# Graph attention, relational graph convolution and GCN layers with layer norms

A Trainium2 kernel in raw Bass, and a series of changes to it. Each change is traced through the code, then its result is given.

The kernel handles 1250 nodes in ten tiles of up to 128 rows and sorts the edges into 90 units of four 128-edge tiles. Each engine has its own instruction stream in one `nc.Block()`, and only semaphores order the streams; `arena` views and eight PSUM banks are reused by hand. After a layer norm and two attention layers, the Tensor engine multiplies the features by each relation's weights in two halves of 384 columns, and the products go to `y_dram`. GpSimd gathers one product row per edge into `graw`, the rows are split into high and low parts, the Tensor engine sums them through one-hot matrices, and the Vector engine adds the sums to `hs`; the first half's gathers run beside the second half's products. The closing graph convolution is interleaved by `PIECES` and `FINAL`, and a last layer norm writes `out`.

## The inputs

The reference program's inputs, by name, type and shape:

~~~text
x: float32 [1250, 768]
src: int32 [41250]
dst: int32 [41250]
edge_type_34: int32 [41250]
L0_gnn_norm_g: float32 [768]
L0_gnn_norm_b: float32 [768]
L0_gnn_W1: float32 [768, 768]
L0_gnn_a_src1: float32 [4, 192]
L0_gnn_a_dst1: float32 [4, 192]
L0_gnn_b1: float32 [768]
L0_gnn_W2: float32 [768, 192]
L0_gnn_a_src2: float32 [2, 96]
L0_gnn_a_dst2: float32 [2, 96]
L0_gnn_b2: float32 [192]
L0_gnn_Wu: float32 [960, 768]
L0_gnn_bu: float32 [768]
L1_gnn_W_rel: float32 [34, 768, 768]
L1_gnn_W_root: float32 [768, 768]
L1_gnn_b_rgcn: float32 [768]
L1_gnn_W_gcn: float32 [768, 768]
L1_gnn_b_gcn: float32 [768]
~~~

## The kernel

This version passes the check below. Parts that the changes do not touch are left out, as marked.

~~~python
from contextlib import ExitStack
import concourse.bass as bass
from concourse import mybir
ALU = mybir.AluOpType
ACT = mybir.ActivationFunctionType
AX = mybir.AxisListType
F32, F32R, F16, BF16, I32 = (mybir.dt.float32, mybir.dt.float32r, mybir.dt.float16,
                             mybir.dt.bfloat16, mybir.dt.int32)
ABSMAX = bass.bass_isa.ReduceOp.absmax
P = 128
def cdiv(a, b):
    return -(-a // b)
def program(nc, x, src, dst, etype, norm_g, norm_b, W1, a_src1, a_dst1, b1, W2, a_src2, a_dst2, b2,
            Wu, bu, W_rel, W_root, b_rgcn, W_gcn, b_gcn, out):
    N, D = x.shape
    E = src.shape[0]
    R = W_rel.shape[0]
    H1, C1 = a_src1.shape
    H2, C2 = a_src2.shape
    D2 = H2 * C2
    NT = cdiv(N, P)
    KT = D // P
    LAST = N - (NT - 1) * P
    EPS, SLOPE, BIG = 1e-5, 0.2, 1e30
    XBITS = 10
    XSCALE = float(1 << XBITS)
    def rows(n):
        return LAST if n == NT - 1 else P
    EP = max(p for p in range(1, P + 1) if E % p == 0)
    EC = E // EP
    UT = 4
    UE = UT * P
    UNITS = (E + NT * UE) // UE
    ET = UNITS * UT
    CW = N + R
    BANK = 512
    CBANKS = [(a, min(a + BANK, CW)) for a in range(0, CW, BANK)]
    NBANKS = [(a, min(a + BANK, N)) for a in range(0, N, BANK)]
    HALVES = 2
    CH = D // HALVES
    ctx = ExitStack()
    with ctx:
        def sb(name, shape, dt):
            return ctx.enter_context(nc.sbuf_tensor(name, shape, dt))
        def sem(name):
            return ctx.enter_context(nc.semaphore(name))
        bank = [ctx.enter_context(nc.psum_tensor(f"bank{i}", [P, BANK], F32)) for i in range(8)]
# ... lines 48 to 52 left out
        VSIZE = 22656
        arena = sb("arena", [P, (V0 + VSIZE) // 4], F32)
        def view(at, shape, dt=F32, parts=P):
            n = 1
            for s in shape:
                n *= s
            size = n * (2 if dt in (F16, BF16) else 4)
            assert at % 4 == 0 and size % 4 == 0 and at + size <= V0 + VSIZE, (at, size)
            v = arena[0:parts, at // 4:(at + size) // 4]
            if dt != F32:
                v = v.bitcast(dt)
            if len(shape) == 2:
                v = v.rearrange("p (a b) -> p a b", a=shape[0])
            elif len(shape) == 3:
                v = v.rearrange("p (a b c) -> p a b c", a=shape[0], b=shape[1])
            return v
# ... lines 69 to 71 left out
        iota = sb("iota", [P, N], F16)
        zeros = sb("zeros", [P, P], F16)
        src_s = sb("src_s", [P, ET], F32)
        dst_s = sb("dst_s", [P, ET], F32)
        typ_s = sb("typ_s", [P, ET], F32)
        w_s = typ_s
        idx_y = sb("idx_y", [P, ET], I32)
        idx_w = sb("idx_w", [P, ET], I32)
        unit_bucket = sb("unit_bucket", [P, UNITS], I32)
        row_a = sb("row_a", [P, D], F32)
        w_now = sb("w_now", [P, UT], F32)
        idx_now = sb("idx_now", [P, 2, UT], I32)
        gcol = sb("gcol", [P, KT], F32)
        bcol = sb("bcol", [P, KT], F32)
        s1 = sb("s1", [P, NT, 2 * H1], F32)
        s2 = sb("s2", [P, NT, 2 * H2], F32)
        mx = sb("mx", [P, NT, H1], F32)
        zz = sb("zz", [P, NT, H1], F32)
# ... lines 90 to 111 left out
        y_dram = [nc.dram_tensor(f"y_half{q}", (R * N, CH), F32, kind="Internal").ap() for q in range(HALVES)]
        w_dram = nc.dram_tensor("rel_inv_dram", (NT * P * R, 1), F32, kind="Internal").ap()
        credit_dram = nc.dram_tensor("credit_dram", (4, 16), F32, kind="Internal").ap()
        x1_dram = nc.dram_tensor("x1_dram", (N, D), F32, kind="Internal").ap()
# ... lines 116 to 134 left out
        TILE = 5000
# ... lines 136 to 149 left out
        NL = 15
# ... lines 151 to 154 left out
        DU = 3
# ... lines 156 to 171 left out
        XB = len(xt)
# ... lines 173 to 176 left out
        XH = view(H0, [KT, N], F16)
        XL = view(H0 + KT * N * 2, [KT, N], F16)
        WB = KT * CH * 4
# ... lines 180 to 188 left out
        HK = KT // HALVES
        uT = view(A0 + 2 * WB, [HK, N])
        share = view(H0, [NT, D])
        afterV = M0 + NT * D * 4
        ot = [view(afterV + i * D * 4, [D]) for i in range(2)]
        x1t = [view(afterV + (2 + i) * D * 4, [D]) for i in range(2)]
        assert HK * N * 4 <= 2 * WB and NT * D * 4 <= M0 - H0 and afterV + 4 * D * 4 <= V0 + VSIZE
        assert A0 + 4 * WB + 8 * CH * 4 <= B0 and UT * CH * 4 == 2 * D * 4
        assert M0 + NT * D * 4 + UT * CH * 4 <= V0 + VSIZE and M0 + (KT + 1) * D * 4 + D * 4 <= V0 + VSIZE
        idx_loaded, x_loaded, w1_loaded, w2_loaded, vec_loaded = (sem(n) for n in (
            "idx_loaded", "x_loaded", "w1_loaded", "w2_loaded", "vec_loaded"))
        const_ready = sem("const_ready")
        pool_seq, dve_seq = sem("pool_seq"), sem("dve_seq")
# ... lines 202 to 230 left out
            def acc(g, b, r, lo=0, hi=None):
                at = (b % g.per) * (g.C + 1)
                return bank[b // g.per][0:r, at + lo:at + (g.C + 1 if hi is None else hi)]
# ... lines 234 to 248 left out
        root_psum, root_added = sem("root_psum"), sem("root_added")
        y_stored = [sem(f"y_stored{i}") for i in range(4)]
        edge_w = sem("edge_w")
        w_loaded_now = [sem(f"w_loaded_now{t}") for t in range(UT)]
        idx_copied = sem("idx_copied")
        g_loaded = [sem(f"g_loaded{i}") for i in range(2 * UT)]
        e_hi, e_lo, e_sum, e_added = sem("e_hi"), sem("e_lo"), sem("e_sum"), sem("e_added")
        wg_loaded, scaled, uT_psum, uT_ready, share_psum, share_ready = (sem(n) for n in (
            "wg_loaded", "scaled", "uT_psum", "uT_ready", "share_psum", "share_ready"))
        x1_added, rest_added = sem("x1_added"), sem("rest_added")
        x1_loaded = [sem("x1_loaded0"), sem("x1_loaded1")]
        gcn_psum, o_var, o_std, o_ready = sem("gcn_psum"), sem("o_var"), sem("o_std"), sem("o_ready")
        out_stored = [sem("out_stored0"), sem("out_stored1")]
        SORT_PARTS = 11
        SORT_STEPS = EC // NL // SORT_PARTS
        H_BANK, HB = 3, 3
        H_EARLY = 7
        H_FIRST = 16
        H_ORDER = ([(n, 0) for n in range(H_EARLY)] + [(n, 1) for n in range(H_EARLY)]
                   + [(n, q) for n in range(H_EARLY, NT) for q in range(HALVES)])
        assert SORT_PARTS * SORT_STEPS * NL == EC
        def h_with(m):
            left = NT * HALVES - H_FIRST
            return range(H_FIRST + left * m // SORT_PARTS, H_FIRST + left * (m + 1) // SORT_PARTS)
        PAIRS = R // 2
        STEPS = HALVES * (R + 1)
        RB = 5
        SUMS = 5
        YB = 4
        PER = cdiv(UNITS, 2 * (PAIRS - 2))
        AGG_PAIRS = UNITS // (2 * PER)
        SPLIT_AT = [1, 4, 7][:PER]
        UNIT_AT = [3, 6, 9][:PER]
        assert R % 2 == 0 and UNITS == AGG_PAIRS * 2 * PER and UNITS % 2 == 0 and AGG_PAIRS <= PAIRS - 2
        assert NT % RB == 0 and 2 * NT % YB == 0 and R * NT % YB == 0
        W_EARLY = NT - 3
        PARTS = NT // 2
        ROOT_AT = [1, 3, 5, 7]
        ROOTS = len(ROOT_AT)
        PART = 2 * ROOTS
        assert HALVES == 2 and NT % 2 == 0
        SUM_GROUPS = [(g, k) for g in range(len(NBANKS)) for k in range(HK)]
        UB = 3
        PIECES = []
        for j, (g, k) in enumerate(SUM_GROUPS):
            if NBANKS[g][1] - NBANKS[g][0] == BANK:
                PIECES += [("sums", j, range(0, NT // 2)), ("sums", j, range(NT // 2, NT))]
            else:
                PIECES += [("sums", j, range(0, NT))]
        PIECES += [("share", n, None) for n in range(NT)]
        sums_of = lambda n: HK * (n * P // BANK + 1)
        FINAL, ahead = [], 1
        for j in range(len(SUM_GROUPS)):
            FINAL.append(("sums", j))
            n = sum(kind == "share" for kind, _ in FINAL)
            if n < NT and sums_of(n) + ahead <= j + 1:
                FINAL.append(("share", n))
        FINAL += [("share", n) for n in range(sum(kind == "share" for kind, _ in FINAL), NT)]
        REST = UNITS - PARTS * PART
        assert REST == 2 * len(PIECES)
        CHAIN = 5
        def step(q, i, j):
            return i * 2 + (q * R + j)
        def wuse(q, i, j):
            return i + (q * PAIRS + 1)
        def yslot(j, n):
            return (j * NT + n) % YB
        def yuse(q, i, j, n):
            return i * (2 * NT // YB) + (q * R * NT // YB + (j * NT + n) // YB)
        def unit(q, i, m, c):
            return i * m + (c + q * UNITS), c % 2, i * (m // 2) + (c // 2 + q * (UNITS // 2))
        class Count:
            def __init__(self, s):
                self.s, self.n = s, 0
            def add(self, ins, k=1):
                self.n += k
                ins.then_inc(self.s, k)
                return self.n
        block = ctx.enter_context(nc.Block())
        @block.sync
        def _(sp):
# ... lines 330 to 332 left out
            sp.dma_start(xs[:, 0:NT - 1, :], x[0:full, :].rearrange("(n p) d -> p n d", p=P)).then_inc(x_loaded, 16)
            sp.dma_start(xs[0:LAST, NT - 1, :], x[full:N, :]).then_inc(x_loaded, 16)
            sp.dma_start(W1s[:, :, 0:D], W1.rearrange("(k p) o -> p k o", p=P)).then_inc(w1_loaded, 16)
            sp.dma_start(row_a[:, :], b1.partition_broadcast(P)).then_inc(row_loaded, 16)
            sp.wait_ge(counts_ready, 1)
            sp.dma_start(W2s[:, :, 0:D2], W2.rearrange("(k p) o -> p k o", p=P)).then_inc(w2_loaded, 16)
            for t, v in ((a_src2, a2s), (a_dst2, a2d)):
                sp.dma_start(v, t.rearrange("h c -> (h c)").partition_broadcast(P)).then_inc(a2_loaded, 16)
            sp.dma_start(b2row, b2.partition_broadcast(P)).then_inc(a2_loaded, 16)
            sp.wait_ge(rel_inv_ready, 1)
            sp.dma_start(w_dram.rearrange("(b p r) one -> p b (r one)", b=NT, p=P), rel_inv[:, :, :])\
                .then_inc(rel_inv_stored, 16)
# ... lines 345 to 371 left out
            for m in range(NT - XB, NT):
                sp.wait_ge(x1_ready, m + 1)
                sp.dma_start(x1_dram[m * P:m * P + rows(m), :], yt[m % 2][0:rows(m), :]).then_inc(x1_stored[m % 2], 16)
            for i in range(2):
                sp.wait_ge(x1_stored[i], 16 * len(range(i, NT, 2)))
            sp.dma_start(row_a[:, :], b_gcn.partition_broadcast(P)).then_inc(row_loaded, 16)
            for n in range(NT):
                sp.dma_start(hs[:, n, :], b_rgcn.partition_broadcast(P)).then_inc(hs_set, 16)
# ... lines 380 to 393 left out
                    sp.wait_ge(w_lo_ready, step(q, PAIRS - 1, j) + 1)
                    load(q + 1, 0, j)
                    store(q, PAIRS - 1, j)
            sp.wait_ge(w_lo_ready, STEPS)
            sp.dma_start(Wg, W_gcn.rearrange("(k p) o -> p k o", p=P)).then_inc(wg_loaded, 16)
            for n in range(NT):
                if n >= 2:
                    sp.wait_ge(rest_added, n - 1)
                sp.dma_start(x1t[n % 2][0:rows(n), :], x1_dram[n * P:n * P + rows(n), :]).then_inc(x1_loaded[n % 2], 16)
            for n in range(NT):
                sp.wait_ge(o_ready, n + 1)
                sp.dma_start(out[n * P:n * P + rows(n), :], ot[n % 2][0:rows(n), :]).then_inc(out_stored[n % 2], 16)
            for i in range(2):
                sp.wait_ge(out_stored[i], 16 * len(range(i, NT, 2)))
        @block.gpsimd
        def _(pool):
            n = Count(pool_seq)
            nc.gpsimd.iota(iota_i, pattern=[[1, N]], base=0, channel_multiplier=0).then_inc(iota_ready, 1)
            nc.gpsimd.memset(ones[:, :], 1.0).then_inc(const_ready, 1)
            nc.gpsimd.memset(zeros[:, :], 0.0).then_inc(const_ready, 1)
            nc.gpsimd.memset(epsc[:, :], EPS).then_inc(const_ready, 1)
            nc.gpsimd.memset(s1[:, :, :], 0.0).then_inc(const_ready, 1)
            nc.gpsimd.memset(s2[:, :, :], 0.0).then_inc(const_ready, 1)
            n.add(nc.gpsimd.memset(ident[:, :], 0.0))
            n.add(nc.gpsimd.memset(tri[:, :], 1.0))
            pool.wait_ge(pool_seq, 2)
            nc.gpsimd.affine_select(out=ident[:, :], in_=ident[:, :], compare_op=ALU.not_equal, fill=1.0, base=0,
                                    pattern=[[-1, P]], channel_multiplier=1).then_inc(const_ready, 1)
            nc.gpsimd.affine_select(out=tri[:, :], in_=tri[:, :], compare_op=ALU.is_gt, fill=0.0, base=0,
                                    pattern=[[1, P]], channel_multiplier=-1).then_inc(const_ready, 1)
            pool.wait_ge(xnT_psum, len(NBANKS) * KT)
            nc.gpsimd.memset(h1a[:, :, :, C1:C1 + 1], 1.0).then_inc(h_ones, 1)
            with pool.Fori(0, EC // NL) as i:
                for k in range(NL):
                    c = i * NL + k
                    pool.wait_ge(oh_lane, c + 1)
                    nc.gpsimd.tensor_tensor(oh_l[0:EP, k, 3, :], oh_l[0:EP, k, 0, :],
                                            typ_f[:, bass.ds(c, 1)].broadcast_to([EP, P]), ALU.mult).then_inc(oh_types, 1)
            pool.wait_ge(sorted_ready, 3)
            with pool.Fori(0, UNITS // DU) as i:
                for j in range(DU):
                    u = i * DU + j
                    pool.wait_ge(cnt_psum, u * len(CBANKS) + 1)
                    off = oh_d[:, j * UT:(j + 1) * UT, :]
                    nc.gpsimd.tensor_tensor(off, iota[:, 0:P].unsqueeze(1).broadcast_to([P, UT, P]),
                                            dst_s[:, bass.ds(u * UT, UT)].unsqueeze(2).broadcast_to([P, UT, P]),
                                            ALU.subtract).then_inc(cnt_diff, 1)
                    pool.wait_ge(cnt_diff, u + 1)
                    nc.gpsimd.tensor_tensor(off, off, off, ALU.mult).then_inc(cnt_square, 1)
            pool.wait_ge(o1T_psum, len(NBANKS) * KT)
            nc.gpsimd.memset(h2[:, :, :, C2:C2 + 1], 1.0).then_inc(h_ones, 1)
            def largest(q, i, j):
                c = slice(j, j + 1)
                pool.wait_ge(w_max, step(q, i, j) + 1)
                pool.nop(nofuse=True)
                nc.gpsimd.partition_all_reduce(wgm[:, c], wabs[:, c], P, ABSMAX).then_inc(w_gmax, 1)
            def weigh(u):
                nc.gpsimd.tensor_copy(idx_now[:, 0, :], idx_w[:, bass.ds(u * UT, UT)]).then_inc(idx_copied, 1)
                pool.wait_ge(idx_copied, u + 1)
                pool.nop(nofuse=True)
                for t in range(UT):
                    nc.gpsimd.indirect_dma_start(
                        out=w_now[:, t:t + 1], out_offset=None, in_=w_dram,
                        in_offset=bass.IndirectOffsetOnAxis(ap=idx_now[:, 0, t:t + 1], axis=0)).then_inc(w_loaded_now[t], 16)
                for t in range(UT):
                    pool.wait_ge(w_loaded_now[t], (u + 1) * 16)
                nc.gpsimd.tensor_copy(w_s[:, bass.ds(u * UT, UT)], w_now[:, :]).then_inc(edge_w, 1)
                pool.wait_ge(edge_w, u + 1)
            def gather(q, i, m, c):
                V, place, _ = unit(q, i, m, c)
                pool.wait_ge(e_hi, V * UT + UT)
                nc.gpsimd.tensor_copy(idx_now[:, place, :], idx_y[:, bass.ds((i * m + c) * UT, UT)]).then_inc(idx_copied, 1)
                pool.wait_ge(idx_copied, V + 1 + UNITS)
                for t in range(UT):
                    pool.wait_ge(e_lo, V * UT + t + 1)
                    pool.nop(nofuse=True)
                    nc.gpsimd.indirect_dma_start(
                        out=graw[place * UT + t], out_offset=None, in_=y_dram[q],
                        in_offset=bass.IndirectOffsetOnAxis(ap=idx_now[:, place, t:t + 1], axis=0))\
                        .then_inc(g_loaded[place * UT + t], 16)
            def stored(q):
                for i in range(YB):
                    pool.wait_ge(y_stored[i], 16 * ((q + 1) * R * NT // YB + 1))
            largest(0, 0, 0)
            largest(0, 0, 1)
            for q in range(HALVES):
                if q:
                    stored(q - 1)
                else:
                    pool.wait_ge(rel_inv_stored, 16)
                with pool.Fori(0, AGG_PAIRS) as i:
                    for j in range(2):
                        for k in range(PER):
                            if q:
                                gather(q - 1, i, 2 * PER, j * PER + k)
# ... lines 489 to 491 left out
                with pool.Fori(AGG_PAIRS, PAIRS - 1) as i:
                    for j in range(2):
                        largest(q, i + 1, j)
                for j in range(2):
                    largest(q + 1, 0, j)
            stored(HALVES - 1)
            with pool.Fori(0, UNITS // 2) as i:
                gather(HALVES - 1, i, 2, 0)
                gather(HALVES - 1, i, 2, 1)
            pool.wait_ge(row_loaded, 48)
            for n in range(NT):
                r = rows(n)
                pool.wait_ge(x1_loaded[n % 2], 16 * (n // 2 + 1))
                pool.wait_ge(share_ready, n + 1)
                nc.gpsimd.tensor_tensor(share[0:r, n, :], share[0:r, n, :], x1t[n % 2][0:r, :], ALU.add).then_inc(x1_added, 1)
                pool.wait_ge(x1_added, n + 1)
                nc.gpsimd.tensor_tensor(share[0:r, n, :], share[0:r, n, :], row_a[0:r, :], ALU.add).then_inc(rest_added, 1)
        @block.scalar
        def _(act):
            col = lambda v: v.rearrange("(k p) -> p k", p=P)
            with nc.allow_non_contiguous_dma(reason="short vectors, a few hundred elements"):
                act.dma_start(gcol[:, :], col(norm_g)).then_inc(vec_loaded, 16)
                act.dma_start(bcol[:, :], col(norm_b)).then_inc(vec_loaded, 16)
# ... lines 515 to 517 left out
            act.wait_ge(var_ready, NT)
            nc.scalar.activation(sd[:, :], mv[:, :, 1], ACT.Sqrt, bias=epsc[:, 0:1]).then_inc(std_ready, 1)
            act.wait_ge(vec_loaded, 64)
            for g in range(len(NBANKS)):
                a, b = NBANKS[g]
                for k in range(KT):
                    act.wait_ge(xnT_psum, g * KT + k + 1)
                    nc.scalar.activation(xnT[:, k, a:b], bank[(g * KT + k) % 6][:, 0:b - a], ACT.Identity,
                                         bias=bcol[:, k:k + 1], scale=gcol[:, k:k + 1]).then_inc(xnT_ready, 1)
            act.wait_ge(const_ready, 7)
            hh = H1 // HALVES
# ... lines 529 to 559 left out
            def dst_onehot(i, c):
                act.wait_ge(cnt_square, i * DU + (c + 1))
                off = oh_d[:, c % DU * UT:(c % DU + 1) * UT, :]
                nc.scalar.activation(off, off, ACT.Relu, bias=ones[:, 0:1], scale=-1.0).then_inc(cnt_dst, 1)
# ... lines 564 to 710 left out
            act.wait_ge(deg_ready, 1)
            nc.scalar.activation(dsq[:, :], deg[:, :], ACT.Sqrt).then_inc(deg_sqrt, 1)
            def sums_out(q, j):
                g, k = SUM_GROUPS[j]
                a, b = NBANKS[g]
                act.wait_ge(uT_psum, q * len(SUM_GROUPS) + j + 1)
                nc.scalar.copy(uT[:, k, a:b], bank[j % UB][:, 0:b - a]).then_inc(uT_ready, 1)
            def share_out(n):
                r = rows(n)
                act.wait_ge(share_psum, n + 1)
                for q in range(HALVES):
                    ins = nc.scalar.activation(share[0:r, n, q * CH:(q + 1) * CH], bank[3 + q][0:r, 0:CH], ACT.Copy,
                                               scale=dinv[0:r, n:n + 1])
                ins.then_inc(share_ready, 1)
            def piece_out(m):
                kind, j, cs = PIECES[m]
                if kind == "share":
                    share_out(j)
                elif cs[-1] == NT - 1:
                    sums_out(0, j)
# ... lines 731 to 733 left out
            for m in range(len(PIECES)):
                edge_high(HALVES - 1, 0, 2, PARTS * PART + 2 * m)
                edge_high(HALVES - 1, 0, 2, PARTS * PART + 2 * m + 1)
                if m:
                    piece_out(m - 1)
            piece_out(len(PIECES) - 1)
            for kind, j in FINAL:
                if kind == "sums":
                    sums_out(1, j)
                else:
                    act.wait_ge(o_var, j + 1)
                    nc.scalar.activation(sd[0:rows(j), j:j + 1], rstd[0:rows(j), j:j + 1], ACT.Sqrt).then_inc(o_std, 1)
        @block.vector
        def _(dve):
            seq = Count(dve_seq)
            def after(ins):
                dve.wait_ge(dve_seq, seq.add(ins))
            dve.wait_ge(iota_ready, 1)
# ... lines 752 to 820 left out
                    if k % 3 == 0:
                        nc.vector.tensor_scalar(oh_l[0:EP, k, 1, :], iota[0:EP, 0:P], lane_f[:, at], src_f[:, at],
                                                ALU.is_equal, ALU.mult)
                    nc.vector.tensor_scalar(oh_t[0:EP, k, :], iota[0:EP, 0:ET], tile_f[:, at], None,
                                            ALU.is_equal).then_inc(oh_ready, 1)
            dve.wait_ge(sorted_ready, 3)
            nc.vector.scalar_tensor_tensor(idx_y[:, :], typ_s[:, :], float(N), src_s[:, :], ALU.mult, ALU.add)
            after(nc.vector.scalar_tensor_tensor(bt_f, bt_f, float(P), dst_s[:, :], ALU.mult, ALU.add))
            after(nc.vector.scalar_tensor_tensor(bt_f, bt_f, float(R), typ_s[:, :], ALU.mult, ALU.add))
            after(nc.vector.tensor_scalar(idx_w[:, :], bt_f, 0.0, None, ALU.max))
            with dve.Fori(0, UNITS // 2) as i:
                for j in range(2):
                    u = i * 2 + j
# ... lines 834 to 852 left out
            after(nc.vector.tensor_scalar(rel_inv[:, :, :], counts[:, :, N:CW], 1.0, None, ALU.max))
            nc.vector.reciprocal(rel_inv[:, :, :], rel_inv[:, :, :]).then_inc(rel_inv_ready, 1)
            dve.wait_ge(h_ready, NT * HALVES)
            for b in range(NT):
# ... lines 857 to 864 left out
            def gat(g):
                nd = [0]
                def spread(colv):
                    if nd[0]:
                        dve.wait_ge(g.bc_psum, nd[0])
                    nd[0] += 1
                    nc.vector.tensor_tensor(diag, ident[:, :].unsqueeze(1).broadcast_to([P, NT, P]),
                                            colv.unsqueeze(2).broadcast_to([P, NT, P]), ALU.mult).then_inc(g.diag, 1)
# ... lines 873 to 896 left out
                def minus(i):
                    h, c = divmod(i, NT)
                    r = rows(c)
                    if c == 0:
                        dve.wait_ge(g.bc, g.H + 2 * h + 2)
                    dve.wait_ge(g.lk, i + 1)
                    nc.vector.scalar_tensor_tensor(ring[i % 4][0:r, :], bcL[0:r, :], g.s[0:r, c, h:h + 1],
                                                   ring[i % 4][0:r, :], ALU.add, ALU.max).then_inc(g.t, 1)
                def normalise(h):
                    dve.wait_ge(g.pv, NT * (h + 1))
                    for k in range(g.banks):
                        tiles = range(k * g.per, min((k + 1) * g.per, NT))
                        full = [b for b in tiles if rows(b) == P]
                        den = bank[k][:, 0:g.per * (g.C + 1)].rearrange("p (a c) -> p a c", c=g.C + 1)[:, 0:len(full), g.C]
                        ins = nc.vector.reciprocal(rden[:, full[0]:full[-1] + 1], den)
                        for b in tiles:
                            if b not in full:
                                ins = nc.vector.reciprocal(rden[0:rows(b), b:b + 1], g.acc(b, rows(b), g.C))
                        after(ins)
                        for b in tiles:
                            r = rows(b)
                            at = slice(h * g.C, (h + 1) * g.C)
                            ins = nc.vector.scalar_tensor_tensor(g.res[0:r, b, at], g.acc(b, r, 0, g.C), rden[0:r, b:b + 1],
                                                                 g.brow[0:r, at], ALU.mult, ALU.add)
                        ins.then_inc(g.out, 1)
                    dve.wait_ge(g.out, g.banks * (h + 1))
# ... lines 923 to 925 left out
                for i in range(g.H * NT):
# ... lines 927 to 930 left out
                    dve.wait_ge(g.ex, i + 1)
                    dve.wait_ge(cT_ready, NT * len(NBANKS)) if i == 0 else None
                    nc.vector.scalar_tensor_tensor(ring[i % 4][0:r, :], ring[i % 4][0:r, :], 1.0, cT[0:r, c, :],
                                                   ALU.min, ALU.mult).then_inc(g.p, 1)
                    if c == 0 and h:
                        normalise(h - 1)
                    if c in (NT - 3, NT - 2) and h + 1 < g.H:
                        spread(lmax[:, :, h + 1] if c == NT - 3 else zz[:, :, h + 1])
                    if c == NT - 1 and h + 1 < g.H:
                        minus(i + 1)
                normalise(g.H - 1)
            dve.wait_ge(mask_ready, NT)
            dve.wait_ge(row_loaded, 16)
            dve.wait_ge(cT_psum, NT * len(NBANKS))
            dve.wait_ge(s1_ready, NT)
            gat(gat1)
            dve.wait_ge(w2_loaded, 16)
            dve.wait_ge(a2_loaded, 48)
            dve.wait_ge(gat1.pv, NT * H1)
            for k in range(KT):
                for j, a in enumerate((a2s, a2d)):
                    after(nc.vector.tensor_tensor(prod2, W2s[:, k, 0:D2], a, ALU.mult))
                    after(nc.vector.tensor_reduce(W2s[:, k, D2 + j * H2:D2 + (j + 1) * H2],
# ... lines 954 to 956 left out
            gat(gat2)
            def scale(q, i, j):
                c, m = j, step(q, i, j)
                dve.wait_ge(w_loaded[c], wuse(q, i, j) * 16)
                nc.vector.tensor_reduce(wabs[:, c:c + 1], w_raw[c], AX.XY, ALU.max, apply_absolute_value=True)\
                    .then_inc(w_max, 1)
                dve.wait_ge(w_gmax, m + 1)
                e, f = wexp[:, 2 * c:2 * c + 1], wexp[:, 2 * c + 1:2 * c + 2]
                bits = lambda v: v[:, c:c + 1].bitcast(I32)
                chain = (
                    (e, bits(wgm), 23, None, ALU.logical_shift_right),
                    (e, e, -1.0, float(127 + 127 + 14), ALU.mult, ALU.add),
                    (e, e, 240.0, 1.0, ALU.min, ALU.max),
                    (f, e, -1.0, float(2 * 127 - XBITS), ALU.mult, ALU.add))
                for k, op in enumerate(chain):
                    nc.vector.tensor_scalar(*op).then_inc(w_chain, 1)
                    dve.wait_ge(w_chain, m * CHAIN + k + 1)
                nc.vector.tensor_scalar(bits(wscale), e, 23, None, ALU.logical_shift_left).then_inc(w_scaled, 1)
            def low(q, i, j):
                c, m = j, step(q, i, j)
                nc.vector.tensor_scalar(winv[:, c:c + 1].bitcast(I32), wexp[:, 2 * c + 1:2 * c + 2], 23, None,
                                        ALU.logical_shift_left).then_inc(w_chain, 1)
                dve.wait_ge(w_chain, (m + 1) * CHAIN)
                dve.wait_ge(w_hi_ready, m + 1)
                nc.vector.scalar_tensor_tensor(w_lo[c], w_raw[c], wscale[:, c:c + 1], w_hi[c],
                                               ALU.mult, ALU.subtract).then_inc(w_lo_ready, 1)
# ... lines 983 to 993 left out
            def layernorm(y, r, n, sem_var, sem_std, done_):
                nc.vector.bn_stats(stats[0:r, n, 0:6], y[0:r, 0:D // 2])
                after(nc.vector.bn_stats(stats[0:r, n, 6:12], y[0:r, D // 2:D]))
                after(nc.vector.bn_aggr(mv[0:r, n, :], stats[0:r, n, :]))
                c = slice(n, n + 1)
                nc.vector.tensor_scalar(rstd[0:r, c], mv[0:r, n, 1:2], EPS, None, ALU.add).then_inc(sem_var, 1)
                dve.wait_ge(sem_std, n + 1)
                rsqrt(small[0:r, c], sd[0:r, c], rstd[0:r, c])
                nc.vector.tensor_scalar(y[0:r, :], y[0:r, :], mv[0:r, n, 0:1], small[0:r, c],
                                        ALU.subtract, ALU.mult).then_inc(done_, 1)
# ... lines 1004 to 1023 left out
            def edge_low(q, i, m, c):
                V, place, _ = unit(q, i, m, c)
                for t in range(UT):
                    at = bass.ds((i * m + c) * UT + t, 1)
                    dve.wait_ge(e_sum, V * UT + t + 1)
                    nc.vector.tensor_scalar(agg_oh[:, t, :], iota[:, 0:P], dst_s[:, at], None, ALU.is_equal)
                    dve.wait_ge(e_hi, V * UT + (t + 1 + 2 * UT))
                    nc.vector.scalar_tensor_tensor(agg_lo[:, t, :], graw[place * UT + t], w_s[:, at],
                                                   agg_hi[:, t, :].bitcast(F32), ALU.mult, ALU.subtract).then_inc(e_lo, 1)
            def edge_add(q, i, m, c, roots=0):
                V, place, _ = unit(q, i, m, c)
                b = dve.value_load(unit_bucket[0:1, bass.ds(i * m + c, 1)], min_val=0, max_val=NT - 1)
                o = bass.ds(b * D + q * CH, CH)
                dve.wait_ge(e_sum, V * UT + 2 * UT)
                dve.wait_ge(e_added, V + 2)
                dve.wait_ge(root_added, roots + ROOTS)
                nc.vector.tensor_tensor(hs_flat[:, o], hs_flat[:, o], bank[SUMS + place][:, 0:CH], ALU.add).then_inc(e_added, 1)
            nc.vector.memset(credit[:, 4:5], 0.0).then_inc(e_lo, 2 * UT)
            nc.vector.memset(credit[:, 5:6], 0.0).then_inc(e_added, 2)
            nc.vector.memset(credit[:, 6:7], 0.0).then_inc(root_added, ROOTS)
            scale(0, 0, 1)
            low(0, 0, 1)
            for q in range(HALVES):
                if q:
                    dve.wait_ge(hs_set, 16 * NT)
                    with dve.Fori(0, AGG_PAIRS) as i:
                        for j in range(2):
                            for k in range(PER):
                                edge_low(q - 1, i, 2 * PER, j * PER + k)
                                edge_add(q - 1, i, 2 * PER, j * PER + k)
                            scale(q, i + 1, j)
                            dve.wait_ge(r_copied, step(q, i, j) * NT + (NT + RB))
                            low(q, i + 1, j)
                with dve.Fori(AGG_PAIRS if q else 0, PAIRS - 1) as i:
                    for j in range(2):
                        scale(q, i + 1, j)
                        dve.wait_ge(r_copied, step(q, i, j) * NT + (NT + RB))
# ... lines 1061 to 1065 left out
            def root_add(i, k):
# ... lines 1067 to 1069 left out
                dve.wait_ge(root_psum, i * ROOTS + (k + 1))
                dve.wait_ge(e_added, i * PART + ((HALVES - 1) * UNITS + ROOT_AT[k] + 2))
                dve.wait_ge(root_added, i * ROOTS + (k + ROOTS))
                nc.vector.scalar_tensor_tensor(hs_flat[0:r, o], bank[k][0:r, 0:CH], winv[0:r, q:q + 1], hs_flat[0:r, o],
# ... lines 1074 to 1099 left out
            edge_add(last, 0, 2, UNITS - 1, 2 * NT)
            dve.wait_ge(e_added, HALVES * UNITS + 2)
            for n in range(NT):
                r = rows(n)
                nc.vector.tensor_scalar(hs[0:r, n, CH:D], hs[0:r, n, CH:D], dinv[0:r, n:n + 1], None,
                                        ALU.mult).then_inc(scaled, 1)
            for n in range(NT):
                r = rows(n)
                y = ot[n % 2]
                dve.wait_ge(gcn_psum, n + 1)
                dve.wait_ge(rest_added, n + 1)
                if n >= 2:
                    dve.wait_ge(out_stored[n % 2], 16 * (n // 2))
                for q in range(HALVES):
                    o = slice(q * CH, (q + 1) * CH)
                    ins = nc.vector.scalar_tensor_tensor(y[0:r, o], bank[3 + 2 * (n % 2) + q][0:r, 0:CH],
                                                         dinv[0:r, n:n + 1], share[0:r, n, o], ALU.mult, ALU.add)
                after(ins)
                layernorm(y, r, n, o_var, o_std, o_ready)
        @block.tensor
        def _(pe):
            pe.wait_ge(const_ready, 7)
            for g, (a, b) in enumerate(NBANKS):
                pe.wait_ge(xn_ready, cdiv(b, P))
                for k in range(KT):
# ... lines 1125 to 1202 left out
            def gat(g, ones_wait, beside=None):
                nb = [0]
                def row():
                    pe.wait_ge(g.diag, nb[0] + 1)
                    if nb[0]:
                        pe.wait_ge(g.bc, nb[0])
                    nb[0] += 1
                    flat = diag.rearrange("p n q -> p (n q)")
                    for j, (a, b) in enumerate(NBANKS):
                        ins = nc.tensor.matmul(bank[5 + j][:, 0:b - a], ones[:, :], flat[:, a:b], start=True, stop=True)
                    ins.then_inc(g.bc_psum, 1)
                for h in range(g.H):
                    row()
                    if beside:
                        beside(h)
                pe.wait_ge(h_ones, ones_wait)
                row()
                row()
                for h in range(g.H):
                    for c in range(NT):
                        pe.wait_ge(g.p, h * NT + c + 1)
                        rc = rows(c)
                        for b in range(NT):
                            r = rows(b)
                            if c == 0 and h and b % g.per == 0:
                                pe.wait_ge(g.out, g.banks * (h - 1) + b // g.per + 1)
                            ins = nc.tensor.matmul(g.acc(b, r), ring[(h * NT + c) % 4][0:rc, b * P:b * P + r],
                                                   g.h[0:rc, c, h, :], start=(c == 0 and b % g.per == 0),
                                                   stop=(c == NT - 1), skip_group_check=True)
                        ins.then_inc(g.pv, 1)
                        if c in (NT - 3, NT - 2) and h + 1 < g.H:
                            row()
# ... lines 1235 to 1316 left out
            x1_turn(NT - 1)
            def edge_sum(q, i, m, c):
                V, place, _ = unit(q, i, m, c)
                acc = bank[SUMS + place][:, 0:CH]
                pe.wait_ge(e_added, V + 1)
                for t in range(UT):
                    pe.wait_ge(e_lo, V * UT + (t + 1 + 2 * UT))
                    nc.tensor.matmul(acc, agg_oh[:, t, :], agg_hi[:, t, :], start=(t == 0), stop=False)
                    nc.tensor.matmul(acc, agg_oh[:, t, :], agg_lo[:, t, :], start=False, stop=(t == UT - 1))\
                        .then_inc(e_sum, 1)
            def product(n, c, acc):
                at = slice(n * P, n * P + rows(n)) if isinstance(n, int) else n
                for k in range(KT):
                    xh, xl = XH[:, k, at], XL[:, k, at]
                    nc.tensor.matmul(acc, xh, w_hi[c][:, k, :], start=(k == 0), stop=False)
                    nc.tensor.matmul(acc, xh, w_lo[c][:, k, :], start=False, stop=False)
                    ins = nc.tensor.matmul(acc, xl, w_hi[c][:, k, :], start=False, stop=(k == KT - 1))
                return ins
            def one_step(q, i, j, edges):
                pe.wait_ge(w_lo_ready, step(q, i, j) + 1)
                for n in range(NT):
                    if edges and n in UNIT_AT:
                        edge_sum(q - 1, i, 2 * PER, j * PER + UNIT_AT.index(n))
                    pe.wait_ge(r_copied, step(q, i, j) * NT + (n + 1))
                    product(n, j, bank[n % RB][0:rows(n), 0:CH]).then_inc(r_psum, 1)
            pe.wait_ge(x1_lo, NT)
            nc.tensor.matmul(bank[7][:, 0:2], zeros[:, :], iota[:, 0:2], start=True, stop=True)\
                .then_inc(e_sum, UT)
            for q in range(HALVES):
                if q:
                    with pe.Fori(0, AGG_PAIRS) as i:
                        for j in range(2):
# ... lines 1349 to 1368 left out
            last_part(PARTS - 1)
            def sums(q, j, cs):
                g, k = SUM_GROUPS[j]
                a, b = NBANKS[g]
                if cs[0] == 0 and q * len(SUM_GROUPS) + j >= UB:
                    pe.wait_ge(uT_ready, q * len(SUM_GROUPS) + j - UB + 1)
                for c in cs:
                    rc = rows(c)
                    at = q * CH + k * P
                    if j == 0:
                        pe.wait_ge(scaled, q * NT + c + 1)
                    ins = nc.tensor.matmul(bank[j % UB][:, 0:b - a], hs[0:rc, c, at:at + P], cT[0:rc, c, a:b],
                                           start=(c == 0), stop=(c == NT - 1))
                if cs[-1] == NT - 1:
                    ins.then_inc(uT_psum, 1)
            def times_wg(q, n, first_bank):
                r = rows(n)
                for o in range(HALVES):
                    for k in range(HK):
                        ins = nc.tensor.matmul(bank[first_bank + o][0:r, 0:CH], uT[:, k, n * P:n * P + r],
                                               Wg[:, q * HK + k, o * CH:(o + 1) * CH], start=(k == 0), stop=(k == HK - 1))
                return ins
            pe.wait_ge(root_added, 2 * NT + ROOTS)
            for m, (kind, j, cs) in enumerate(PIECES):
# ... lines 1393 to 1396 left out
                else:
                    if j == 0:
                        pe.wait_ge(wg_loaded, 16)
                        pe.wait_ge(uT_ready, len(SUM_GROUPS))
                    else:
                        pe.wait_ge(share_ready, j)
                    times_wg(0, j, 3).then_inc(share_psum, 1)
            pe.wait_ge(e_added, HALVES * UNITS + 2)
            pe.wait_ge(share_ready, NT)
            for kind, j in FINAL:
                if kind == "sums":
                    sums(1, j, range(NT))
                else:
                    pe.wait_ge(uT_ready, len(SUM_GROUPS) + sums_of(j))
                    if j >= 2:
                        pe.wait_ge(o_var, j - 1)
                    times_wg(1, j, 3 + 2 * (j % 2)).then_inc(gcn_psum, 1)
_INS = ['x', 'src', 'dst', 'edge_type_34', 'L0_gnn_norm_g', 'L0_gnn_norm_b', 'L0_gnn_W1', 'L0_gnn_a_src1',
        'L0_gnn_a_dst1', 'L0_gnn_b1', 'L0_gnn_W2', 'L0_gnn_a_src2', 'L0_gnn_a_dst2', 'L0_gnn_b2', 'L0_gnn_Wu',
        'L0_gnn_bu', 'L1_gnn_W_rel', 'L1_gnn_W_root', 'L1_gnn_b_rgcn', 'L1_gnn_W_gcn', 'L1_gnn_b_gcn']
_OUTS = [((1250, 768), 'float32')]
def kernel(**inputs):
    import numpy as _np
# ... lines 1420 to 1424 left out
    for name in _INS:
        a = _np.ascontiguousarray(inputs[name])
        arrays[f"in_{name}_dram"] = a
        args.append(nc.dram_tensor(f"in_{name}_dram", a.shape, _mybir.dt.from_np(a.dtype), kind="ExternalInput").ap())
    for i, (shape, dtype) in enumerate(_OUTS):
        dt = _mybir.dt.from_np(_np.dtype(dtype))
        args.append(nc.dram_tensor(f"out_{i}_dram", shape, dt, kind="ExternalOutput").ap())
# ... lines 1432 to 1436 left out
~~~

## The check

Each version is built for the chip and then run in the instruction-level simulator with its race detector on. The run must end, and the outputs must be finite and agree with the reference within bounds. A version can fail by a data race (a PSUM bank conflict among them), a semaphore race, a deadlock, NaN or inf, wrong values, a read of memory that it has not written, or a refusal by the build. The simulator fills memory that was never written with NaN and refuses most reads of bytes that still belong to an earlier tile.

## Change 1, to the kernel above

~~~diff
--- before.py
+++ after.py
@@ -75,12 +75,13 @@
         dst_s = sb("dst_s", [P, ET], F32)
         typ_s = sb("typ_s", [P, ET], F32)
         w_s = typ_s
-        idx_y = sb("idx_y", [P, ET], I32)
+        idx_y = sb("idx_y", [P, ET + UT], I32)
         idx_w = sb("idx_w", [P, ET], I32)
         unit_bucket = sb("unit_bucket", [P, UNITS], I32)
         row_a = sb("row_a", [P, D], F32)
         w_now = sb("w_now", [P, UT], F32)
-        idx_now = sb("idx_now", [P, 2, UT], I32)
+        IDXB = 3
+        idx_now = sb("idx_now", [P, IDXB, UT], I32)
         gcol = sb("gcol", [P, KT], F32)
         bcol = sb("bcol", [P, KT], F32)
         s1 = sb("s1", [P, NT, 2 * H1], F32)
@@ -307,6 +308,7 @@
         REST = UNITS - PARTS * PART
         assert REST == 2 * len(PIECES)
         CHAIN = 5
+        assert UNITS % (2 * IDXB) == 0 and 2 * PER % IDXB == 0
         def step(q, i, j):
             return i * 2 + (q * R + j)
         def wuse(q, i, j):
@@ -459,17 +461,20 @@
                     pool.wait_ge(w_loaded_now[t], (u + 1) * 16)
                 nc.gpsimd.tensor_copy(w_s[:, bass.ds(u * UT, UT)], w_now[:, :]).then_inc(edge_w, 1)
                 pool.wait_ge(edge_w, u + 1)
+            def next_rows(q, i, m, c):
+                nc.gpsimd.tensor_copy(idx_now[:, c % IDXB, :], idx_y[:, bass.ds((i * m + c) * UT, UT)]).then_inc(idx_copied, 1)
             def gather(q, i, m, c):
                 V, place, _ = unit(q, i, m, c)
-                pool.wait_ge(e_hi, V * UT + UT)
-                nc.gpsimd.tensor_copy(idx_now[:, place, :], idx_y[:, bass.ds((i * m + c) * UT, UT)]).then_inc(idx_copied, 1)
-                pool.wait_ge(idx_copied, V + 1 + UNITS)
+                pool.wait_ge(idx_copied, i * m + (c + UNITS + q * (UNITS + 1) + 1))
                 for t in range(UT):
+                    if t == UT - 1:
+                        pool.wait_ge(e_hi, V * UT + UT)
+                        next_rows(q, i, m, c + 1)
                     pool.wait_ge(e_lo, V * UT + t + 1)
                     pool.nop(nofuse=True)
                     nc.gpsimd.indirect_dma_start(
                         out=graw[place * UT + t], out_offset=None, in_=y_dram[q],
-                        in_offset=bass.IndirectOffsetOnAxis(ap=idx_now[:, place, t:t + 1], axis=0))\
+                        in_offset=bass.IndirectOffsetOnAxis(ap=idx_now[:, c % IDXB, t:t + 1], axis=0))\
                         .then_inc(g_loaded[place * UT + t], 16)
             def stored(q):
                 for i in range(YB):
@@ -479,6 +484,7 @@
             for q in range(HALVES):
                 if q:
                     stored(q - 1)
+                    next_rows(q - 1, 0, 2 * PER, 0)
                 else:
                     pool.wait_ge(rel_inv_stored, 16)
                 with pool.Fori(0, AGG_PAIRS) as i:
@@ -495,9 +501,10 @@
                 for j in range(2):
                     largest(q + 1, 0, j)
             stored(HALVES - 1)
-            with pool.Fori(0, UNITS // 2) as i:
-                gather(HALVES - 1, i, 2, 0)
-                gather(HALVES - 1, i, 2, 1)
+            next_rows(HALVES - 1, 0, 2 * IDXB, 0)
+            with pool.Fori(0, UNITS // (2 * IDXB)) as i:
+                for c in range(2 * IDXB):
+                    gather(HALVES - 1, i, 2 * IDXB, c)
             pool.wait_ge(row_loaded, 48)
             for n in range(NT):
                 r = rows(n)
@@ -824,7 +831,8 @@
                     nc.vector.tensor_scalar(oh_t[0:EP, k, :], iota[0:EP, 0:ET], tile_f[:, at], None,
                                             ALU.is_equal).then_inc(oh_ready, 1)
             dve.wait_ge(sorted_ready, 3)
-            nc.vector.scalar_tensor_tensor(idx_y[:, :], typ_s[:, :], float(N), src_s[:, :], ALU.mult, ALU.add)
+            nc.vector.memset(idx_y[:, ET:ET + UT], 0)
+            nc.vector.scalar_tensor_tensor(idx_y[:, 0:ET], typ_s[:, :], float(N), src_s[:, :], ALU.mult, ALU.add)
             after(nc.vector.scalar_tensor_tensor(bt_f, bt_f, float(P), dst_s[:, :], ALU.mult, ALU.add))
             after(nc.vector.scalar_tensor_tensor(bt_f, bt_f, float(R), typ_s[:, :], ALU.mult, ALU.add))
             after(nc.vector.tensor_scalar(idx_w[:, :], bt_f, 0.0, None, ALU.max))
@@ -1050,8 +1058,9 @@
                         for j in range(2):
                             for k in range(PER):
                                 edge_low(q - 1, i, 2 * PER, j * PER + k)
+                                if k == PER - 1:
+                                    scale(q, i + 1, j)
                                 edge_add(q - 1, i, 2 * PER, j * PER + k)
-                            scale(q, i + 1, j)
                             dve.wait_ge(r_copied, step(q, i, j) * NT + (NT + RB))
                             low(q, i + 1, j)
                 with dve.Fori(AGG_PAIRS if q else 0, PAIRS - 1) as i:
@@ -1339,6 +1348,8 @@
                         edge_sum(q - 1, i, 2 * PER, j * PER + UNIT_AT.index(n))
                     pe.wait_ge(r_copied, step(q, i, j) * NT + (n + 1))
                     product(n, j, bank[n % RB][0:rows(n), 0:CH]).then_inc(r_psum, 1)
+                if edges and NT in UNIT_AT:
+                    edge_sum(q - 1, i, 2 * PER, j * PER + UNIT_AT.index(NT))
             pe.wait_ge(x1_lo, NT)
             nc.tensor.matmul(bank[7][:, 0:2], zeros[:, :], iota[:, 0:2], start=True, stop=True)\
                 .then_inc(e_sum, UT)
~~~

The change copies each unit's `idx_y` rows into a three-slot `idx_now` one unit ahead through `next_rows`, pads `idx_y`, moves `scale` before the last `edge_add`, and lets `one_step` issue an `edge_sum` after its loop. Two things are to be checked: whether the `idx_now` slot that `next_rows` overwrites has no gather still reading it, and whether each `idx_copied` wait in `gather` covers its own unit's copy.

`UNITS` is 90 and `PER` is 3, so both gathering loops run six units a trip, a multiple of `IDXB`. In `gather` for unit V, `next_rows` writes slot `(c + 1) % IDXB`, last used by unit V-2. Ahead of it stands `pool.wait_ge(e_hi, V * UT + UT)`. `edge_low` awaits `V * UT + (t + 1 + 2 * UT)` for its own tile, so V*4+4 is the fourth tile of unit V-2. `edge_low` reads `graw` without a `g_loaded` wait of its own, so in the working kernel that count stands for landed gathers. The slot has no reader left. The first three gathers no longer follow the `e_hi` wait, but each awaits `e_lo` at `V * UT + t + 1`, which `edge_low` of unit V-2 raises after its own `e_hi` wait and its read of that `graw` tile.

`weigh` leaves `idx_copied` at 90. Each half adds one copy before its loop and one per unit. Unit V of the first half awaits 91+V, its own copy; the half ends at 181, and the second half's first wait is 90+91+1 = 182. The Trainium skill's GPSIMD Engine Reference says consecutive Pool instructions are no barrier between cores; this wait is that barrier. A half's last copy reads columns 360 to 363, the zeroed pad.

`UNIT_AT` lacks 10, so no trailing `edge_sum` is issued. The moved `scale` awaits nothing that the last `edge_add` raises.

Verdict: it passes the check.

Result: the version passed the check.

## Change 2, on top of change 1

~~~diff
--- before.py
+++ after.py
@@ -279,7 +279,7 @@
         PER = cdiv(UNITS, 2 * (PAIRS - 2))
         AGG_PAIRS = UNITS // (2 * PER)
         SPLIT_AT = [1, 4, 7][:PER]
-        UNIT_AT = [3, 6, 9][:PER]
+        UNIT_AT = [4, 7, 10][:PER]
         assert R % 2 == 0 and UNITS == AGG_PAIRS * 2 * PER and UNITS % 2 == 0 and AGG_PAIRS <= PAIRS - 2
         assert NT % RB == 0 and 2 * NT % YB == 0 and R * NT % YB == 0
         W_EARLY = NT - 3
@@ -484,7 +484,6 @@
             for q in range(HALVES):
                 if q:
                     stored(q - 1)
-                    next_rows(q - 1, 0, 2 * PER, 0)
                 else:
                     pool.wait_ge(rel_inv_stored, 16)
                 with pool.Fori(0, AGG_PAIRS) as i:
~~~

The change moves `UNIT_AT` to `[4, 7, 10]` and removes the `next_rows` call that precedes the loop gathering for the first half. Two things are to be checked: whether `idx_copied` can reach the count on which that half's first `gather` waits, and whether the `edge_sum` at position `NT` is issued before any wait that depends on its `e_sum` increments.

The assertion on `REST` has 25 pieces and 40 earlier units, so `UNITS` is 90. `weigh` increments `idx_copied` once per unit, which makes 90 when GpSimd reaches the second pass of `for q in range(HALVES)`. There `stored(q - 1)` is now followed directly by the loop. The first `gather` is called with `q - 1` = 0, i = 0 and c = 0, and its wait `i * m + (c + UNITS + q * (UNITS + 1) + 1)` is 91.

Every increment still to come is in `next_rows`, and its first call stands in this same `gather`, under `t == UT - 1`, behind the wait. GpSimd waits for its own later instruction. Slot 0 would also still hold the indices `weigh` left there, but the wait comes before any gather reads it.

The `edge_sum` at position 10 follows the tenth `product` and precedes the next step's `w_lo_ready` wait, so its place is in order, yet it is not reached. With no row gathered, `edge_low` waits for `e_hi` at 9. `e_lo` keeps its credit of 8, and the Tensor engine waits for 9 in the `edge_sum` at n = 4.

Verdict: it deadlocks.

Result: the version deadlocked.

~~~text
DeadlockException: Deadlock detected!
simulate(): machine quiescent with 9 timeline(s) still parked — deadlock:
  Core 0: PL waits for an instruction of its own.
  The program has branches, so an instruction said to be still to come may never run.
  Core 0: PL is stuck at I-17583 (FusedRegOps, just before kernel.py:475): idx_copied (Sem212) is 90 and must be >= 91. PL I-1253 (TensorCopy, kernel.py:465) would add 1, but comes 14 instructions after this wait, on the same engine; 12 more instructions would add to it.
  Core 0: SP is stuck at I-17532 (FusedRegOps, just before kernel.py:387): r_copied (Sem199) is 346 and must be >= 347. ACT I-5516 (Activation, kernel.py:694) adds 1 on each pass of its loop, and ACT is stuck in that loop at I-17929; 59 more instructions would add to it.
[cut]
~~~

## Change 3, to the kernel above

~~~diff
--- before.py
+++ after.py
@@ -255,7 +255,6 @@
         e_hi, e_lo, e_sum, e_added = sem("e_hi"), sem("e_lo"), sem("e_sum"), sem("e_added")
         wg_loaded, scaled, uT_psum, uT_ready, share_psum, share_ready = (sem(n) for n in (
             "wg_loaded", "scaled", "uT_psum", "uT_ready", "share_psum", "share_ready"))
-        x1_added, rest_added = sem("x1_added"), sem("rest_added")
         x1_loaded = [sem("x1_loaded0"), sem("x1_loaded1")]
         gcn_psum, o_var, o_std, o_ready = sem("gcn_psum"), sem("o_var"), sem("o_std"), sem("o_ready")
         out_stored = [sem("out_stored0"), sem("out_stored1")]
@@ -296,14 +295,6 @@
             else:
                 PIECES += [("sums", j, range(0, NT))]
         PIECES += [("share", n, None) for n in range(NT)]
-        sums_of = lambda n: HK * (n * P // BANK + 1)
-        FINAL, ahead = [], 1
-        for j in range(len(SUM_GROUPS)):
-            FINAL.append(("sums", j))
-            n = sum(kind == "share" for kind, _ in FINAL)
-            if n < NT and sums_of(n) + ahead <= j + 1:
-                FINAL.append(("share", n))
-        FINAL += [("share", n) for n in range(sum(kind == "share" for kind, _ in FINAL), NT)]
         REST = UNITS - PARTS * PART
         assert REST == 2 * len(PIECES)
         CHAIN = 5
@@ -397,12 +388,15 @@
             sp.wait_ge(w_lo_ready, STEPS)
             sp.dma_start(Wg, W_gcn.rearrange("(k p) o -> p k o", p=P)).then_inc(wg_loaded, 16)
             for n in range(NT):
+                r = rows(n)
                 if n >= 2:
-                    sp.wait_ge(rest_added, n - 1)
-                sp.dma_start(x1t[n % 2][0:rows(n), :], x1_dram[n * P:n * P + rows(n), :]).then_inc(x1_loaded[n % 2], 16)
-            for n in range(NT):
-                sp.wait_ge(o_ready, n + 1)
-                sp.dma_start(out[n * P:n * P + rows(n), :], ot[n % 2][0:rows(n), :]).then_inc(out_stored[n % 2], 16)
+                    sp.wait_ge(o_ready, n - 1)
+                sp.dma_start(x1t[n % 2][0:r, :], x1_dram[n * P:n * P + r, :]).then_inc(x1_loaded[n % 2], 16)
+                if n >= 1:
+                    sp.wait_ge(o_ready, n)
+                    sp.dma_start(out[(n - 1) * P:n * P, :], ot[(n - 1) % 2][:, :]).then_inc(out_stored[(n - 1) % 2], 16)
+            sp.wait_ge(o_ready, NT)
+            sp.dma_start(out[(NT - 1) * P:N, :], ot[(NT - 1) % 2][0:LAST, :]).then_inc(out_stored[(NT - 1) % 2], 16)
             for i in range(2):
                 sp.wait_ge(out_stored[i], 16 * len(range(i, NT, 2)))
         @block.gpsimd
@@ -498,14 +492,6 @@
             with pool.Fori(0, UNITS // 2) as i:
                 gather(HALVES - 1, i, 2, 0)
                 gather(HALVES - 1, i, 2, 1)
-            pool.wait_ge(row_loaded, 48)
-            for n in range(NT):
-                r = rows(n)
-                pool.wait_ge(x1_loaded[n % 2], 16 * (n // 2 + 1))
-                pool.wait_ge(share_ready, n + 1)
-                nc.gpsimd.tensor_tensor(share[0:r, n, :], share[0:r, n, :], x1t[n % 2][0:r, :], ALU.add).then_inc(x1_added, 1)
-                pool.wait_ge(x1_added, n + 1)
-                nc.gpsimd.tensor_tensor(share[0:r, n, :], share[0:r, n, :], row_a[0:r, :], ALU.add).then_inc(rest_added, 1)
         @block.scalar
         def _(act):
             col = lambda v: v.rearrange("(k p) -> p k", p=P)
@@ -737,12 +723,12 @@
                 if m:
                     piece_out(m - 1)
             piece_out(len(PIECES) - 1)
-            for kind, j in FINAL:
-                if kind == "sums":
-                    sums_out(1, j)
-                else:
-                    act.wait_ge(o_var, j + 1)
-                    nc.scalar.activation(sd[0:rows(j), j:j + 1], rstd[0:rows(j), j:j + 1], ACT.Sqrt).then_inc(o_std, 1)
+            for j in range(len(SUM_GROUPS)):
+                sums_out(1, j)
+            for n in range(NT):
+                r = rows(n)
+                act.wait_ge(o_var, n + 1)
+                nc.scalar.activation(sd[0:r, n:n + 1], rstd[0:r, n:n + 1], ACT.Sqrt).then_inc(o_std, 1)
         @block.vector
         def _(dve):
             seq = Count(dve_seq)
@@ -1103,11 +1089,13 @@
                 r = rows(n)
                 nc.vector.tensor_scalar(hs[0:r, n, CH:D], hs[0:r, n, CH:D], dinv[0:r, n:n + 1], None,
                                         ALU.mult).then_inc(scaled, 1)
+            dve.wait_ge(row_loaded, 48)
             for n in range(NT):
                 r = rows(n)
                 y = ot[n % 2]
+                dve.wait_ge(x1_loaded[n % 2], 16 * (n // 2 + 1))
                 dve.wait_ge(gcn_psum, n + 1)
-                dve.wait_ge(rest_added, n + 1)
+                dve.wait_ge(share_ready, n + 1)
                 if n >= 2:
                     dve.wait_ge(out_stored[n % 2], 16 * (n // 2))
                 for q in range(HALVES):
@@ -1115,6 +1103,8 @@
                     ins = nc.vector.scalar_tensor_tensor(y[0:r, o], bank[3 + 2 * (n % 2) + q][0:r, 0:CH],
                                                          dinv[0:r, n:n + 1], share[0:r, n, o], ALU.mult, ALU.add)
                 after(ins)
+                after(nc.vector.tensor_tensor(y[0:r, :], y[0:r, :], x1t[n % 2][0:r, :], ALU.add))
+                after(nc.vector.tensor_tensor(y[0:r, :], y[0:r, :], row_a[0:r, :], ALU.add))
                 layernorm(y, r, n, o_var, o_std, o_ready)
         @block.tensor
         def _(pe):
@@ -1403,14 +1393,21 @@
                     times_wg(0, j, 3).then_inc(share_psum, 1)
             pe.wait_ge(e_added, HALVES * UNITS + 2)
             pe.wait_ge(share_ready, NT)
-            for kind, j in FINAL:
-                if kind == "sums":
-                    sums(1, j, range(NT))
-                else:
-                    pe.wait_ge(uT_ready, len(SUM_GROUPS) + sums_of(j))
-                    if j >= 2:
-                        pe.wait_ge(o_var, j - 1)
-                    times_wg(1, j, 3 + 2 * (j % 2)).then_inc(gcn_psum, 1)
+            ahead = 2
+            done = 0
+            for j in range(len(SUM_GROUPS)):
+                sums(1, j, range(NT))
+                groups = (j + 1 - ahead) // HK
+                while groups > 0 and done < min(groups * BANK // P, NT):
+                    pe.wait_ge(uT_ready, len(SUM_GROUPS) + groups * HK)
+                    if done >= 2:
+                        pe.wait_ge(o_var, done - 1)
+                    times_wg(1, done, 3 + 2 * (done % 2)).then_inc(gcn_psum, 1)
+                    done += 1
+            pe.wait_ge(uT_ready, 2 * len(SUM_GROUPS))
+            for n in range(done, NT):
+                pe.wait_ge(o_var, n - 1)
+                times_wg(1, n, 3 + 2 * (n % 2)).then_inc(gcn_psum, 1)
 _INS = ['x', 'src', 'dst', 'edge_type_34', 'L0_gnn_norm_g', 'L0_gnn_norm_b', 'L0_gnn_W1', 'L0_gnn_a_src1',
         'L0_gnn_a_dst1', 'L0_gnn_b1', 'L0_gnn_W2', 'L0_gnn_a_src2', 'L0_gnn_a_dst2', 'L0_gnn_b2', 'L0_gnn_Wu',
         'L0_gnn_bu', 'L1_gnn_W_rel', 'L1_gnn_W_root', 'L1_gnn_b_rgcn', 'L1_gnn_W_gcn', 'L1_gnn_b_gcn']
~~~

The change moves the final `x1t` and `row_a` additions from GpSimd to the Vector engine, interleaves the last loads and stores, and replaces `FINAL` with separate loops. Two things are to be checked: whether `o_var` can reach each count awaited before `times_wg` while the Scalar engine runs every `sums_out` before any `Sqrt`, and whether `o_ready` and `out_stored` protect reused `x1t` and `ot` slots.

`layernorm` raises `o_var` once per tile and then waits for `o_std` at n+1. Only the Scalar engine's Sqrt loop raises `o_std`, and that loop follows all nine `sums_out(1, j)`. On the Tensor engine `groups` is `(j + 1 - ahead) // HK`, which first becomes 1 at j = 4, with five `sums` issued. The `while` then takes tiles 0 to 3: tiles 0 and 1 need no `o_var`, tile 2 needs 1 and tile 3 needs 2.

The Vector engine raises `o_var` to 1 for tile 0 and stops for `o_std` at 1. The Scalar engine stops in `sums_out(1, 5)`, which needs `uT_psum` at 15 while it stands at 14. `sums(1, 5)` is behind the Tensor engine's wait for `o_var` at 2. The three engines form a circle.

The slots are protected. A load into `x1t[n % 2]` awaits `o_ready` at n-1, raised by tile n-2 after its additions read that slot. `ot[n % 2]` is rewritten after `out_stored[n % 2]` reaches `16 * (n // 2)`, one store per earlier tile there. The circle closes regardless.

Verdict: it deadlocks.

Result: the version deadlocked.

~~~text
DeadlockException: Deadlock detected!
simulate(): machine quiescent with 58 timeline(s) still parked — deadlock:
  core 0 I-10519: parked on SemWait { wait: SyncWait { sync_type: semaphore, id: 235, ant_name: Some("o_std"), wait_mode: sem_ge_imm, wait_value: Some(1), wait_reg: None }, receive_overhead_ns: 7 }
  core 0 I-10521: parked on DeviceAcquire { device: Engine { engine: DVE, component: WAIT_STAGE }, role: OTHER, parts: DeviceParts { mask: 65535, mode: 0 } }
  core 0 I-10523: parked on DeviceAcquire { device: Engine { engine: DVE, component: WAIT_STAGE }, role: OTHER, parts: DeviceParts { mask: 65535, mode: 0 } }
  core 0 I-10525: parked on DeviceAcquire { device: Engine { engine: DVE, component: WAIT_STAGE }, role: OTHER, parts: DeviceParts { mask: 65535, mode: 0 } }
[cut]
~~~

## Change 4, to the kernel above

~~~diff
--- before.py
+++ after.py
@@ -934,8 +934,6 @@
                                                    ALU.min, ALU.mult).then_inc(g.p, 1)
                     if c == 0 and h:
                         normalise(h - 1)
-                    if c in (NT - 3, NT - 2) and h + 1 < g.H:
-                        spread(lmax[:, :, h + 1] if c == NT - 3 else zz[:, :, h + 1])
                     if c == NT - 1 and h + 1 < g.H:
                         minus(i + 1)
                 normalise(g.H - 1)
@@ -944,6 +942,7 @@
             dve.wait_ge(cT_psum, NT * len(NBANKS))
             dve.wait_ge(s1_ready, NT)
             gat(gat1)
+            nc.vector.reciprocal(rel_inv[:, :, :], rel_inv[:, :, :]).then_inc(rel_inv_ready, 1)
             dve.wait_ge(w2_loaded, 16)
             dve.wait_ge(a2_loaded, 48)
             dve.wait_ge(gat1.pv, NT * H1)
@@ -1050,8 +1049,9 @@
                         for j in range(2):
                             for k in range(PER):
                                 edge_low(q - 1, i, 2 * PER, j * PER + k)
+                                if k == PER - 1:
+                                    scale(q, i + 1, j)
                                 edge_add(q - 1, i, 2 * PER, j * PER + k)
-                            scale(q, i + 1, j)
                             dve.wait_ge(r_copied, step(q, i, j) * NT + (NT + RB))
                             low(q, i + 1, j)
                 with dve.Fori(AGG_PAIRS if q else 0, PAIRS - 1) as i:
~~~

The change removes the `spread` calls from the head loop of `gat`, adds an in-place `reciprocal` of `rel_inv` after `gat(gat1)`, and moves `scale` before the last `edge_add`. Two things are to be checked: whether `g.diag` and `g.bc` still reach every count awaited for later heads, and whether the added `reciprocal` leaves `rel_inv` correct and ordered against the store to `w_dram`.

`spread` fills `diag` and increments `g.diag`; each `row()` on the Tensor engine waits for `g.diag` at `nb[0] + 1`. With H heads, H+2 rows come before the Tensor engine's head loop. Inside it, two more per head run under `c in (NT - 3, NT - 2) and h + 1 < g.H`, the very condition of the deleted calls, which spread head h+1's columns. `hh = H1 // HALVES` divides the heads by two, so `gat1` has a head 1.

After the matmuls of h = 0, c = 7, the Tensor engine waits for `g.diag` at H+3, while the remaining spreads serve only the H+2 earlier rows. The Vector engine ends head 0 with `minus(i + 1)`, which needs `g.bc` at H+4, a count of rows that are never formed. Neither engine can move.

The first `reciprocal` makes inverses, and the store to `w_dram` starts at `rel_inv_ready` 1. The added one turns them back into counts and awaits no `rel_inv_stored`, so no printed wait orders it after that store. This second fault stands after `gat(gat1)`, which never finishes, so the deadlock is met first.

Verdict: it deadlocks.

Result: the version deadlocked.

~~~text
DeadlockException: Deadlock detected!
simulate(): machine quiescent with 13 timeline(s) still parked — deadlock:
  The program has branches, so an instruction said to be still to come may never run.
  Core 0: PE is stuck at I-13020 (EventSemaphore, just before kernel.py:1212): gat1_diag (Sem148) is 6 and must be >= 7. Everything found on this core that adds to it has run; DVE I-7440 (TensorTensor, kernel.py:871) is the last in program order.
  Core 0: SP is stuck at I-67 (DMACopy, kernel.py:346): gat1_out (Sem157) is 0 and must be >= 20. DVE I-7494 (TensorScalarPtr, kernel.py:919) would add 1, but comes 7 instructions after I-7482, where DVE is stuck; 19 more instructions would add to it.
[cut]
~~~
